# Modulated layer norm, selective state scan and routed expert network, batched

A Trainium2 kernel in raw Bass, and a series of changes to it. Each change is traced through the code, then its result is given.

The kernel processes 8 batches of 512 tokens with 128 features: a modulated layer norm, projections, a 3-tap convolution, a 16-state scan, a second layer norm and three expert networks. A prologue normalises, projects and convolves every batch. The function `step` then pipelines five stages over the batches, with 8 scan units of 2 states each per step and steps 3 to 6 inside a hardware loop. The tensor engine fills the eight PSUM banks, Activation evaluates functions and evacuates, Vector scans and combines, Pool adds units and forms small statistics, and the sync engine stores each batch. Every order between engines, and most orders inside one engine, is set by an explicit semaphore count.

## The inputs

The reference program's inputs, by name, type and shape:

~~~text
L0_attn_x: float32 [8, 512, 128]
L0_attn_W_in: float32 [256, 128]
L0_attn_conv_w: float32 [128, 3]
L0_attn_W_x: float32 [96, 128]
L0_attn_W_dt: float32 [128, 64]
L0_attn_b_dt: float32 [128]
L0_attn_A_log: float32 [128, 16]
L0_attn_D_param: float32 [128]
L0_attn_W_C: float32 [128, 16]
L0_attn_W_out: float32 [128, 128]
L0_ffn_gate_w: float32 [2, 128]
L0_ffn_w1: float32 [2, 128, 512]
L0_ffn_b1: float32 [2, 512]
L0_ffn_w2: float32 [2, 512, 128]
L0_ffn_b2: float32 [2, 128]
L0_ffn_sw1: float32 [128, 512]
L0_ffn_sb1: float32 [512]
L0_ffn_sw2: float32 [512, 128]
L0_ffn_sb2: float32 [128]
L0_c: float32 [8, 128]
L0_wmod: float32 [128, 768]
~~~

## The kernel

This version passes the check below.

~~~python
from contextlib import ExitStack
import numpy as np
import concourse.bass as bass
from concourse import mybir
FP32 = mybir.dt.float32
FP32R = mybir.dt.float32r
BF16 = mybir.dt.bfloat16
ALU = mybir.AluOpType
ACT = mybir.ActivationFunctionType
AX = mybir.AxisListType.X
BATCH, T, D = 8, 512, 128
STATES, RANK, HIDDEN, EXPERTS = 16, 64, 512, 2
NETS = EXPERTS + 1
CHUNKS = T // 128
HCH = HIDDEN // 128
TILES = NETS * HCH
PER_UNIT = 2
UNITS = STATES // PER_UNIT
ADDS = UNITS - 1
HALF = 32
LN_EPS, DT_EPS, GATE_FLOOR = 1e-5, 1e-5, 0.25
RING = 4
G_RING = 3
COLS = {}
_at = 0
for _name, _n in (("conv", 3), ("b_dt", 1), ("a_log", STATES), ("d", 1), ("b1", TILES), ("b2", NETS),
                  ("c", BATCH), ("gate", EXPERTS)):
    COLS[_name] = (_at, _at + _n)
    _at += _n
N_COLS = _at
SLOT_TILES = [list(range(-(-TILES * k // UNITS), -(-TILES * (k + 1) // UNITS))) for k in range(UNITS)]
MISC_ORDER = [("mask", -2), ("c", -1), ("o", -1), ("b", 1), ("x2t", -1), ("dt", 1), ("xn2t", -1), ("gate", -1)]
def adaln_kernel(nc, x, xT, cols, wsq, wmod, wlow, w1, w2, sel, ident, outT):
    ctx = ExitStack()
    with ctx:
        def sb(name, shape, dt=FP32):
            return ctx.enter_context(nc.sbuf_tensor(name, shape, dt))
        def sem(name):
            return ctx.enter_context(nc.semaphore(name))
        cols_sb = sb("cols_sb", [128, N_COLS])
        wsq_sb = sb("wsq_sb", [128, 4 * D])
        wmod_sb = sb("wmod_sb", [128, 6 * D])
        wlow_sb = sb("wlow_sb", [RANK, 4 * D])
        w1_sb = sb("w1_sb", [128, NETS, HIDDEN])
        w2_sb = sb("w2_sb", [128, NETS, HCH, D])
        sel_in = sb("sel_in", [128, STATES])
        ident_sb = sb("ident_sb", [128, 128])
        ident_bf = sb("ident_bf", [128, 128], BF16)
        sel_sb = sb("sel_sb", [128, STATES, 128], FP32R)
        m_dt = sb("m_dt", [128, D])
        m_c = sb("m_c", [128, D])
        a_pos = sb("a_pos", [128, STATES])
        a_neg = sb("a_neg", [128, STATES])
        b2_sum = sb("b2_sum", [128, 1])
        b2_gb = sb("b2_gb", [128, BATCH])
        c_silu = sb("c_silu", [128, BATCH])
        mod = sb("mod", [128, 6, BATCH])
        g_sign = sb("g_sign", [128, 2, BATCH])
        g_size = sb("g_size", [128, 2, BATCH])
        ones_col = sb("ones_col", [128, 1])
        half_neg = sb("half_neg", [128, BATCH * CHUNKS])
        eps_row = sb("eps_row", [128, CHUNKS])
        minus_row = sb("minus_row", [128, CHUNKS])
        def col(name, i=0, n=1):
            return cols_sb[:, COLS[name][0] + i:COLS[name][0] + i + n]
        w_xc, w_z = wsq_sb[:, 0:D], wsq_sb[:, D:2 * D]
        w_out = wsq_sb[:, 2 * D:3 * D]
        w_b = wsq_sb[:, 3 * D:4 * D]
        x_res = sb("x_res", [128, BATCH * T])
        xs_all = sb("xs_all", [128, BATCH * T])
        zs_all = sb("zs_all", [128, BATCH * T])
        dt_two = sb("dt_two", [128, 2, T])
        u_two = sb("u_two", [128, 2, T])
        b_two = sb("b_two", [128, 2, T], FP32R)
        x_tok = sb("x_tok", [128, BATCH, CHUNKS, D])
        a_stats = sb("a_stats", [128, BATCH * CHUNKS, 6])
        a_mean = sb("a_mean", [128, BATCH * CHUNKS])
        a_diff = sb("a_diff", [128, BATCH * CHUNKS])
        a_var = sb("a_var", [128, BATCH * CHUNKS])
        a_rstd = sb("a_rstd", [128, BATCH * CHUNKS])
        x_norm = sb("x_norm", [128, 2, CHUNKS, D])
        h1 = sb("h1", [128, 2, T])
        conv = sb("conv", [128, 2, T])
        y_sb, attn = h1[:, 0], h1[:, 1]
        x2_norm, x2_tok = x_norm[:, 0], x_tok[:, 0]
        a_ring = sb("a_ring", [128, RING, PER_UNIT, T])
        s_ring = sb("s_ring", [128, RING, PER_UNIT, T])
        s_acc = sb("s_acc", [128, PER_UNIT, T])
        s_sum = sb("s_sum", [128, T])
        dt_abs = sb("dt_abs", [128, T])
        dt_log = sb("dt_log", [128, T])
        dt_pos = sb("dt_pos", [128, T])
        x2 = sb("x2", [128, CHUNKS, 128])
        b_stats = sb("b_stats", [128, CHUNKS, 6])
        b_mv = sb("b_mv", [128, CHUNKS, 2])
        b_var = sb("b_var", [128, CHUNKS])
        b_rstd = sb("b_rstd", [128, CHUNKS])
        neg_mean = sb("neg_mean", [128, CHUNKS])
        b_shift = sb("b_shift", [128, CHUNKS])
        h2 = sb("h2", [128, NETS, T])
        g_max = sb("g_max", [128, CHUNKS])
        g_sub = sb("g_sub", [128, CHUNKS, EXPERTS])
        g_exp = sb("g_exp", [128, CHUNKS, EXPERTS])
        g_den = sb("g_den", [128, CHUNKS])
        g_inv = sb("g_inv", [128, CHUNKS])
        g_prob = sb("g_prob", [128, CHUNKS, EXPERTS])
        g_first = sb("g_first", [128, CHUNKS], BF16)
        g_ring = sb("g_ring", [128, G_RING, T])
        out_sb = sb("out_sb", [128, T])
        bank = ctx.enter_context(nc.psum_tensor("bank", [128, 8, 512], FP32))
        misc = bank[:, 7, :]
        net_out = bank[:, 6, :]
        ld_cols, ld_wsq, ld_wmod, ld_wlow = sem("ld_cols"), sem("ld_wsq"), sem("ld_wmod"), sem("ld_wlow")
        ld_w1, ld_w2, ld_sel, ld_ident, ld_xT = sem("ld_w1"), sem("ld_w2"), sem("ld_sel"), sem("ld_ident"), sem("ld_xT")
        ld_x = [sem("ld_x_0"), sem("ld_x_1"), sem("ld_x_2_3"), sem("ld_x_rest")]
        consts_set, sel_done, ident_done, cond_done = sem("consts_set"), sem("sel_done"), sem("ident_done"), sem("cond_done")
        mod_mm, low_mm, mod_done, low_done = sem("mod_mm"), sem("low_mm"), sem("mod_done"), sem("low_done")
        a_exp_done, a_done, mod_step = sem("a_exp_done"), sem("a_done"), sem("mod_step")
        a_stats_done, a_sum_done = sem("a_stats_done"), sem("a_sum_done")
        a_rstd_done = sem("a_rstd_done")
        a_norm_done, a_xt_done, a_h_done = sem("a_norm_done"), sem("a_xt_done"), sem("a_h_done")
        xc_mm, z_mm, conv_mid, conv_done = sem("xc_mm"), sem("z_mm"), sem("conv_mid"), sem("conv_done")
        zs_done, xs_done = sem("zs_done"), sem("xs_done")
        b_mm, b_hi, b_lo, dt_mm = sem("b_mm"), sem("b_hi"), sem("b_lo"), sem("dt_mm")
        dt_act, dt_relu, dt_done, u_done = sem("dt_act"), sem("dt_relu"), sem("dt_done"), sem("u_done")
        b_cast, decay_done, bu_done, scan_done = sem("b_cast"), sem("decay_done"), sem("bu_done"), sem("scan_done")
        units_added, sum_done = sem("units_added"), sem("sum_done")
        c_mm, cs_done, y_done, o_mm, attn_done, x2_done = (sem("c_mm"), sem("cs_done"), sem("y_done"), sem("o_mm"),
                                                           sem("attn_done"), sem("x2_done"))
        x2t_mm, b_stats_done, b_mv_done = sem("x2t_mm"), sem("b_stats_done"), sem("b_mv_done")
        x2_tok_done = sem("x2_tok_done")
        b_var_done, b_rstd_done, b_norm_done = sem("b_var_done"), sem("b_rstd_done"), sem("b_norm_done")
        x2b_done, xn2t_mm, h2_done = sem("x2b_done"), sem("xn2t_mm"), sem("h2_done")
        gate_mm, gate_dve, gate_exp = sem("gate_mm"), sem("gate_dve"), sem("gate_exp")
        mask_mm, first_done, second_done = sem("mask_mm"), sem("first_done"), sem("second_done")
        hid_mm, hid_done, net_mm = sem("hid_mm"), sem("hid_done"), sem("net_mm")
        out_done, stored = sem("out_done"), sem("stored")
        MISC_FREED = {"b": (b_lo, 1, 1), "gate": (gate_dve, 6, 2), "c": (cs_done, 1, 1), "o": (attn_done, 1, 1),
                      "mask": (first_done, 1, 1), "dt": (dt_act, 3, 1), "x2t": (x2_tok_done, 1, 1),
                      "xn2t": (h2_done, 1, 1)}
        def seq(tile, b):
            return tile[:, bass.ds(b * T, T)]
        def settled(eng):
            eng.wait_ge(consts_set, 5)
        def units_released(i, k):
            k -= RING
            if k < 0:
                i, k = i - 1, k + UNITS
            return ADDS * i + max(k, 1)
        def stages(i):
            if not isinstance(i, int):
                return dict.fromkeys(("prepare", "scan", "mix", "experts", "finish"), True)
            return {n: 0 <= i + o < BATCH for n, o in
                    (("prepare", 1), ("scan", 0), ("mix", -1), ("experts", -2), ("finish", -3))}
        FIRST_LOOPED, END_LOOPED = 3, BATCH - 1
        GROUPS = [(0, 1), (1, 2), (2, 4), (4, BATCH)]
        def run_steps(eng, step):
            for i in range(FIRST_LOOPED):
                step(i, i % 2)
            with eng.Fori(0, (END_LOOPED - FIRST_LOOPED) // 2) as q:
                for half in range(2):
                    step(FIRST_LOOPED + half + 2 * q, (FIRST_LOOPED + half) % 2)
            for i in range(END_LOOPED, BATCH + 3):
                step(i, i % 2)
        block = ctx.enter_context(nc.Block())
        @block.sync
        def _(sp):
            x_v = x.rearrange("b (c p) d -> p b c d", p=128)
            for (first, end), loaded in zip(GROUPS, ld_x):
                sp.dma_start(x_tok[:, first:end], x_v[:, first:end]).then_inc(loaded, 16)
                if first == 0:
                    sp.dma_start(ident_sb[:], ident).then_inc(ld_ident, 16)
                    sp.dma_start(wsq_sb[:], wsq).then_inc(ld_wsq, 16)
            sp.dma_start(wlow_sb[:], wlow).then_inc(ld_wlow, 16)
            sp.dma_start(sel_in[:], sel).then_inc(ld_sel, 16)
            sp.dma_start(x_res[:], xT).then_inc(ld_xT, 16)
            sp.dma_start(w1_sb[:], w1).then_inc(ld_w1, 16)
            sp.dma_start(w2_sb[:], w2).then_inc(ld_w2, 16)
            with sp.Fori(0, BATCH) as b:
                sp.wait_ge(out_done, b + 1)
                sp.dma_start(outT[:, bass.ds(b * T, T)], out_sb[:]).then_inc(stored, 16)
            sp.wait_ge(stored, 16 * BATCH)
        @block.tensor
        def _(pe):
            pe.wait_ge(ld_wmod, 16)
            pe.wait_ge(cond_done, 1)
            for m in range(6):
                last = nc.tensor.matmul(bank[:, 2, m * BATCH:(m + 1) * BATCH], wmod_sb[:, m * D:(m + 1) * D], c_silu[:],
                                        start=True, stop=True)
            last.then_inc(mod_mm, 1)
            def transposes(b, par):
                pe.wait_ge(a_norm_done, CHUNKS * b + CHUNKS)
                if not isinstance(b, int) or b >= 2:
                    pe.wait_ge(a_h_done, b - 1)
                for c in range(CHUNKS):
                    last = nc.tensor.transpose(bank[:, 4 + par, c * 128:(c + 1) * 128], x_norm[:, par, c], ident_sb[:])
                last.then_inc(a_xt_done, 1)
            def project(b, par):
                pe.wait_ge(a_h_done, b + 1)
                if not isinstance(b, int) or b >= 2:
                    pe.wait_ge(conv_done, 2 * b - 2)
                nc.tensor.matmul(bank[:, 6 + par], w_xc, h1[:, par], start=True, stop=True).then_inc(xc_mm, 1)
                if not isinstance(b, int) or b >= 2:
                    pe.wait_ge(zs_done, b - 1)
                nc.tensor.matmul(bank[:, par], w_z, h1[:, par], start=True, stop=True).then_inc(z_mm, 1)
            pe.wait_ge(ld_ident, 16)
            transposes(0, 0)
            pe.wait_ge(ld_wlow, 16)
            nc.tensor.matmul(bank[:, 3, 0:D], wlow_sb[:, 0:D], wlow_sb[:, D:2 * D], start=True, stop=True)
            nc.tensor.matmul(bank[:, 3, D:2 * D], wlow_sb[:, 2 * D:3 * D], wlow_sb[:, 3 * D:4 * D],
                             start=True, stop=True).then_inc(low_mm, 1)
            pe.wait_ge(ld_wsq, 16)
            transposes(1, 1)
            project(0, 0)
            with pe.Fori(0, BATCH // 2 - 1) as q:
                b = 2 * q + 1
                transposes(b + 1, 0)
                project(b, 1)
                transposes(b + 2, 1)
                project(b + 1, 0)
            project(BATCH - 1, 1)
            pe.wait_ge(mod_done, 1)
            pe.wait_ge(low_done, 2)
            pe.wait_ge(xs_done, 1)
            nc.tensor.matmul(bank[:, 2], w_b, seq(xs_all, 0), start=True, stop=True).then_inc(b_mm, 1)
            nc.tensor.matmul(bank[:, 3], m_dt[:], seq(xs_all, 0), start=True, stop=True).then_inc(dt_mm, 1)
            pe.wait_ge(zs_done, BATCH)
            pe.wait_ge(dt_relu, 1)
            pe.wait_ge(dt_act, 1)
            pe.wait_ge(sel_done, 1)
            pe.wait_ge(ident_done, 1)
            pe.wait_ge(ld_w1, 16)
            pe.wait_ge(ld_w2, 16)
            def misc_free(user, i):
                names = [n for n, _ in MISC_ORDER]
                at = names.index(user)
                if isinstance(i, int):
                    for n, (name, o) in enumerate(MISC_ORDER):
                        done = min(max(i + o + (n < at), 0), BATCH)
                        if done and name != user:
                            s, per, read = MISC_FREED[name]
                            pe.wait_ge(s, per * (done - 1) + read)
                else:
                    name, o = MISC_ORDER[at - 1]
                    s, per, read = MISC_FREED[name]
                    pe.wait_ge(s, per * (i + o - (at == 0)) + read)
            def step(i, par):
                on = stages(i)
                p, j, f = i + 1, i - 1, i - 2
                def hidden(t):
                    if t == 0:
                        pe.wait_ge(h2_done, f + 1)
                    if t == HCH:
                        pe.wait_ge(first_done, f + 1)
                    if t == 2 * HCH:
                        pe.wait_ge(second_done, f + 1)
                    n = TILES * f + t - 1
                    if not isinstance(f, int) or n > 0:
                        pe.wait_ge(hid_done, n)
                    e, m = divmod(t, HCH)
                    nc.tensor.matmul(bank[:, 4 + t % 2], w1_sb[:, e, m * 128:(m + 1) * 128], h2[:, e],
                                     start=True, stop=True).then_inc(hid_mm, 1)
                def output(t):
                    e, m = divmod(t, HCH)
                    if t == 0 and (not isinstance(f, int) or f > 0):
                        pe.wait_ge(out_done, f)
                    pe.wait_ge(hid_done, TILES * f + t + 1)
                    nc.tensor.matmul(net_out, w2_sb[:, e, m], g_ring[:, t % G_RING],
                                     start=(t == 0), stop=(t == TILES - 1)).then_inc(net_mm, 1)
                def experts_tiles(k):
                    for t in SLOT_TILES[k]:
                        hidden(t)
                        if t:
                            output(t - 1)
                    if k == UNITS - 1:
                        output(TILES - 1)
                for k in range(UNITS):
                    if on["scan"]:
                        if k == 0:
                            pe.wait_ge(b_lo, i + 1)
                        n = UNITS * i + k - 1
                        if not isinstance(i, int) or n > 0:
                            pe.wait_ge(scan_done, n)
                        for s in range(PER_UNIT):
                            last = nc.tensor.matmul(bank[:, PER_UNIT * (k % 2) + s], sel_sb[:, PER_UNIT * k + s],
                                                    b_two[:, par], start=True, stop=True)
                        last.then_inc(b_cast, 1)
                    if k == 0 and on["experts"]:
                        misc_free("mask", i)
                        pe.wait_ge(gate_dve, 6 * f + 6)
                        for c in range(CHUNKS):
                            last = nc.tensor.matmul(misc[:, c * 128:(c + 1) * 128],
                                                    g_first[:, c:c + 1].to_broadcast([128, 128]), ident_bf[:],
                                                    start=True, stop=True)
                        last.then_inc(mask_mm, 1)
                    if k == 1 and on["mix"]:
                        misc_free("c", i)
                        nc.tensor.matmul(misc, m_c[:], seq(xs_all, j), start=True, stop=True).then_inc(c_mm, 1)
                    if k == 2 and on["mix"]:
                        misc_free("o", i)
                        pe.wait_ge(y_done, j + 1)
                        nc.tensor.matmul(misc, w_out, y_sb, start=True, stop=True).then_inc(o_mm, 1)
                    if k == 3 and on["prepare"]:
                        if isinstance(i, int) and i == 0:
                            pe.wait_ge(conv_done, 2 * BATCH)
                            pe.wait_ge(xs_done, BATCH)
                        misc_free("b", i)
                        nc.tensor.matmul(misc, w_b, seq(xs_all, p), start=True, stop=True).then_inc(b_mm, 1)
                    if k == 4 and on["mix"]:
                        misc_free("x2t", i)
                        pe.wait_ge(x2_done, j + 1)
                        for c in range(CHUNKS):
                            last = nc.tensor.transpose(misc[:, c * 128:(c + 1) * 128], x2[:, c], ident_sb[:])
                        last.then_inc(x2t_mm, 1)
                    if k == 5 and on["prepare"]:
                        misc_free("dt", i)
                        nc.tensor.matmul(misc, m_dt[:], seq(xs_all, p), start=True, stop=True).then_inc(dt_mm, 1)
                    if k == 6 and on["mix"]:
                        misc_free("xn2t", i)
                        pe.wait_ge(b_norm_done, CHUNKS * j + CHUNKS)
                        for c in range(CHUNKS):
                            last = nc.tensor.transpose(misc[:, c * 128:(c + 1) * 128], x2_norm[:, c], ident_sb[:])
                        last.then_inc(xn2t_mm, 1)
                    if k == 7 and on["mix"]:
                        misc_free("gate", i)
                        for c in range(CHUNKS):
                            last = nc.tensor.matmul(misc[:, EXPERTS * c:EXPERTS * (c + 1)], h2[:, 0, c * 128:(c + 1) * 128],
                                                    col("gate", 0, EXPERTS), start=True, stop=True)
                        last.then_inc(gate_mm, 1)
                    if on["experts"]:
                        experts_tiles(k)
            run_steps(pe, step)
        @block.scalar
        def _(act):
            act.dma_start(cols_sb[:], cols).then_inc(ld_cols, 16)
            act.dma_start(wmod_sb[:], wmod).then_inc(ld_wmod, 16)
            act.wait_ge(ld_cols, 16)
            nc.scalar.activation(c_silu[:], col("c", 0, BATCH), ACT.Silu).then_inc(cond_done, 1)
            def modulate(b, par):
                act.wait_ge(a_xt_done, b + 1)
                if not isinstance(b, int) or b >= 2:
                    act.wait_ge(z_mm, b - 1)
                settled(act)
                nc.scalar.activation(h1[:, par], bank[:, 4 + par], ACT.Identity, bias=mod[:, 0, bass.ds(b, 1)],
                                     scale=mod[:, 1, bass.ds(b, 1)]).then_inc(a_h_done, 1)
            def middle_tap_and_z(b, par):
                act.wait_ge(xc_mm, b + 1)
                if not isinstance(b, int) or b >= 2:
                    act.wait_ge(xs_done, b - 1)
                nc.scalar.activation(conv[:, par], bank[:, 6 + par], ACT.Copy, scale=col("conv", 1)).then_inc(conv_mid, 1)
                act.wait_ge(z_mm, b + 1)
                settled(act)
                nc.scalar.activation(seq(zs_all, b), bank[:, par], ACT.Silu).then_inc(zs_done, 1)
            def silu_conv(b, par):
                act.wait_ge(conv_done, 2 * b + 2)
                settled(act)
                nc.scalar.activation(seq(xs_all, b), conv[:, par], ACT.Silu).then_inc(xs_done, 1)
            def split_b(p, par, projected):
                act.wait_ge(b_mm, p + 1)
                nc.scalar.activation(b_two[:, par], projected, ACT.Copy).then_inc(b_hi, 1)
            def dt_parts(p, projected):
                act.wait_ge(dt_mm, p + 1)
                if not isinstance(p, int) or p > 0:
                    act.wait_ge(dt_done, p)
                nc.scalar.activation(dt_pos[:], projected, ACT.Relu, bias=col("b_dt")).then_inc(dt_relu, 1)
                nc.scalar.activation(dt_abs[:], projected, ACT.Abs, bias=col("b_dt")).then_inc(dt_act, 1)
            def dt_logarithm(p):
                act.wait_ge(dt_act, 3 * p + 1)
                nc.scalar.activation(dt_abs[:], dt_abs[:], ACT.Exp, scale=-1.0).then_inc(dt_act, 1)
                act.wait_ge(dt_act, 3 * p + 2)
                nc.scalar.activation(dt_log[:], dt_abs[:], ACT.Ln, bias=ones_col[:]).then_inc(dt_act, 1)
            def decays(i, k, par):
                if k == 0:
                    act.wait_ge(dt_done, i + 1)
                n = UNITS * i + k - RING + 1
                if not isinstance(i, int) or n > 0:
                    act.wait_ge(scan_done, n)
                for s in range(PER_UNIT):
                    n = PER_UNIT * k + s
                    last = nc.scalar.activation(a_ring[:, k % RING, s, 1:T], dt_two[:, par, 1:T], ACT.Exp,
                                                scale=a_neg[:, n:n + 1])
                last.then_inc(decay_done, 1)
            act.wait_ge(mod_done, 1)
            modulate(0, 0)
            modulate(1, 1)
            middle_tap_and_z(0, 0)
            with act.Fori(0, BATCH // 2 - 1) as q:
                b = 2 * q + 1
                modulate(b + 1, 0)
                middle_tap_and_z(b, 1)
                silu_conv(b - 1, 0)
                modulate(b + 2, 1)
                middle_tap_and_z(b + 1, 0)
                silu_conv(b, 1)
            middle_tap_and_z(BATCH - 1, 1)
            silu_conv(BATCH - 2, 0)
            split_b(0, 0, bank[:, 2])
            dt_parts(0, bank[:, 3])
            silu_conv(BATCH - 1, 1)
            nc.scalar.preload_act_table_set("natural_log_exp_and_others")
            dt_logarithm(0)
            nc.scalar.activation(a_pos[:], col("a_log", 0, STATES), ACT.Exp).then_inc(a_exp_done, 1)
            act.wait_ge(a_exp_done, 1)
            nc.scalar.activation(a_neg[:], a_pos[:], ACT.Copy, scale=-1.0).then_inc(a_done, 1)
            act.wait_ge(a_done, 1)
            act.wait_ge(consts_set, 5)
            decays(0, 0, 0)
            def step(i, par):
                on = stages(i)
                p, j, f = i + 1, i - 1, i - 2
                for k in range(UNITS):
                    if k == 3 and on["prepare"]:
                        split_b(p, 1 - par, misc)
                    if k == 4 and on["mix"]:
                        act.wait_ge(x2t_mm, j + 1)
                        if not isinstance(j, int) or j > 0:
                            act.wait_ge(b_norm_done, CHUNKS * j)
                        nc.scalar.activation(x2_tok.rearrange("p c d -> p (c d)"), misc, ACT.Copy).then_inc(x2_tok_done, 1)
                        act.wait_ge(x2_done, j + 1)
                        settled(act)
                        nc.scalar.activation(seq(x_res, j), x2[:].rearrange("p c t -> p (c t)"), ACT.Identity,
                                             bias=b2_gb[:, bass.ds(j, 1)]).then_inc(x2b_done, 1)
                    if k == 5 and on["mix"]:
                        act.wait_ge(b_rstd_done, 2 * j + 2)
                        for c in range(CHUNKS):
                            nc.scalar.activation(x2_norm[:, c], x2_tok[:, c], ACT.Identity, bias=b_shift[:, c:c + 1],
                                                 scale=b_rstd[:, c:c + 1]).then_inc(b_norm_done, 1)
                    if k == 5 and on["prepare"]:
                        dt_parts(p, misc)
                    if k == 6 and on["mix"]:
                        act.wait_ge(xn2t_mm, j + 1)
                        if not isinstance(j, int) or j > 0:
                            act.wait_ge(second_done, j)
                            act.wait_ge(hid_mm, TILES * (j - 1) + HCH)
                        settled(act)
                        nc.scalar.activation(h2[:, 0], misc, ACT.Identity, bias=mod[:, 3, bass.ds(j, 1)],
                                             scale=mod[:, 4, bass.ds(j, 1)]).then_inc(h2_done, 1)
                    if k == 7 and on["mix"]:
                        act.wait_ge(gate_dve, 6 * j + 2)
                        nc.scalar.activation(g_exp[:], g_sub[:], ACT.Exp).then_inc(gate_exp, 1)
                    if on["experts"]:
                        for t in SLOT_TILES[k]:
                            act.wait_ge(hid_mm, TILES * f + t + 1)
                            n = TILES * f + t - G_RING + 1
                            if not isinstance(f, int) or n > 0:
                                act.wait_ge(net_mm, n)
                            nc.scalar.activation(g_ring[:, t % G_RING], bank[:, 4 + t % 2], ACT.Relu,
                                                 bias=col("b1", t)).then_inc(hid_done, 1)
                    if k == 5 and on["prepare"]:
                        dt_logarithm(p)
                    if k < UNITS - 1 and on["scan"]:
                        decays(i, k + 1, par)
                    if k == UNITS - 1 and on["prepare"]:
                        decays(p, 0, 1 - par)
            run_steps(act, step)
        @block.vector
        def _(dve):
            nc.vector.memset(ones_col[:], 1.0).then_inc(consts_set, 1)
            nc.vector.memset(half_neg[:], -0.5).then_inc(consts_set, 1)
            nc.vector.memset(a_ring[:, :, :, 0:1], 0.0).then_inc(consts_set, 1)
            nc.vector.memset(eps_row[:], LN_EPS).then_inc(consts_set, 1)
            nc.vector.memset(minus_row[:], -1.0).then_inc(consts_set, 1)
            def statistics(n):
                first, end = GROUPS[n]
                dve.wait_ge(ld_x[n], 16)
                for b in range(first, end):
                    for c in range(CHUNKS):
                        last = nc.vector.bn_stats(a_stats[:, CHUNKS * b + c], x_tok[:, b, c])
                last.then_inc(a_stats_done, 1)
                g = slice(CHUNKS * first, CHUNKS * end)
                even, odd = a_stats[:, g, 0:3], a_stats[:, g, 3:6]
                dve.wait_ge(a_stats_done, n + 1)
                nc.vector.tensor_tensor(a_mean[:, g], even[:, :, 1], odd[:, :, 1], ALU.add)
                nc.vector.tensor_tensor(a_diff[:, g], even[:, :, 1], odd[:, :, 1], ALU.subtract)
                nc.vector.tensor_tensor(a_var[:, g], even[:, :, 2], odd[:, :, 2], ALU.add).then_inc(a_sum_done, 1)
                dve.wait_ge(a_sum_done, 3 * n + 1)
                nc.vector.tensor_scalar(a_mean[:, g], a_mean[:, g], 0.5, None, ALU.mult)
                nc.vector.tensor_scalar(a_var[:, g], a_var[:, g], 1.0 / D, LN_EPS, ALU.mult, ALU.add)
                nc.vector.scalar_tensor_tensor(a_diff[:, g], a_diff[:, g], 0.25, a_diff[:, g],
                                               ALU.mult, ALU.mult).then_inc(a_sum_done, 1)
                dve.wait_ge(a_sum_done, 3 * n + 2)
                nc.vector.tensor_tensor(a_var[:, g], a_var[:, g], a_diff[:, g], ALU.add).then_inc(a_sum_done, 1)
            def normalise(b, par):
                if not isinstance(b, int) or b >= 2:
                    dve.wait_ge(a_xt_done, b - 1)
                for c in range(CHUNKS):
                    stat = bass.ds(b * CHUNKS + c, 1)
                    nc.vector.tensor_scalar(x_norm[:, par, c], x_tok[:, bass.ds(b, 1), c], a_mean[:, stat],
                                            a_rstd[:, stat], ALU.subtract, ALU.mult).then_inc(a_norm_done, 1)
            def convolve(b, par):
                xc = bank[:, 6 + par]
                dve.wait_ge(conv_mid, b + 1)
                nc.vector.scalar_tensor_tensor(conv[:, par, 1:T], xc[:, 0:T - 1], col("conv", 0), conv[:, par, 1:T],
                                               ALU.mult, ALU.add).then_inc(conv_done, 1)
                dve.wait_ge(conv_done, 2 * b + 1)
                nc.vector.scalar_tensor_tensor(conv[:, par, 0:T - 1], xc[:, 1:T], col("conv", 2), conv[:, par, 0:T - 1],
                                               ALU.mult, ALU.add).then_inc(conv_done, 1)
            def b_low(p, par, projected):
                dve.wait_ge(b_hi, p + 1)
                low = b_two[HALF:2 * HALF, par]
                nc.vector.tensor_tensor(low, projected[HALF:2 * HALF], low, ALU.subtract).then_inc(b_lo, 1)
            def dt_sum(p, par):
                dve.wait_ge(dt_relu, p + 1)
                dve.wait_ge(dt_act, 3 * p + 3)
                nc.vector.scalar_tensor_tensor(dt_two[:, par], dt_log[:], DT_EPS, dt_pos[:],
                                               ALU.add, ALU.add).then_inc(dt_done, 1)
            statistics(0)
            statistics(1)
            dve.wait_ge(mod_mm, 1)
            mps = bank[:, 2, 0:6 * BATCH].rearrange("p (m b) -> p m b", b=BATCH)
            nc.vector.tensor_copy(mod[:], mps).then_inc(mod_step, 1)
            nc.vector.tensor_tensor(b2_sum[:], col("b2", 0), col("b2", 1), ALU.add).then_inc(mod_step, 1)
            dve.wait_ge(mod_step, 2)
            gates, scales = mod[:, 2:6:3], mod[:, 1:5:3]
            nc.vector.tensor_scalar(scales, scales, 1.0, None, ALU.add).then_inc(mod_step, 1)
            nc.vector.tensor_scalar(g_sign[:], gates, 0.0, 2.0, ALU.is_ge, ALU.mult).then_inc(mod_step, 1)
            nc.vector.tensor_scalar(g_size[:], gates, -1.0, GATE_FLOOR, ALU.mult, ALU.max).then_inc(mod_step, 1)
            nc.vector.tensor_tensor(b2_sum[:], b2_sum[:], col("b2", 2), ALU.add).then_inc(mod_step, 1)
            dve.wait_ge(mod_step, 6)
            nc.vector.tensor_tensor(g_size[:], gates, g_size[:], ALU.max).then_inc(mod_step, 1)
            dve.wait_ge(mod_step, 7)
            nc.vector.scalar_tensor_tensor(gates, g_sign[:], -1.0, g_size[:], ALU.add, ALU.mult).then_inc(mod_step, 1)
            dve.wait_ge(mod_step, 8)
            nc.vector.tensor_scalar(b2_gb[:], mod[:, 5], b2_sum[:], None, ALU.mult).then_inc(mod_done, 1)
            dve.wait_ge(a_rstd_done, 2)
            normalise(0, 0)
            normalise(1, 1)
            statistics(2)
            dve.wait_ge(low_mm, 1)
            nc.vector.tensor_copy(m_dt[:], bank[:, 3, 0:D]).then_inc(low_done, 1)
            nc.vector.tensor_copy(m_c[:], bank[:, 3, D:2 * D]).then_inc(low_done, 1)
            dve.wait_ge(ld_ident, 16)
            nc.vector.tensor_copy(ident_bf[:], ident_sb[:]).then_inc(ident_done, 1)
            statistics(3)
            dve.wait_ge(a_rstd_done, 3)
            normalise(2, 0)
            convolve(0, 0)
            normalise(3, 1)
            convolve(1, 1)
            dve.wait_ge(a_rstd_done, 4)
            with dve.Fori(1, BATCH // 2 - 1) as q:
                for half in range(2):
                    normalise(2 * q + half + 2, half)
                    convolve(2 * q + half, half)
            convolve(BATCH - 2, 0)
            convolve(BATCH - 1, 1)
            b_low(0, 0, bank[:, 2])
            dt_sum(0, 0)
            def step(i, par):
                on = stages(i)
                p, j, f, w = i + 1, i - 1, i - 2, i - 3
                for k in range(UNITS):
                    pair = bank[:, PER_UNIT * (k % 2):PER_UNIT * (k % 2) + PER_UNIT]
                    if on["scan"]:
                        if k == 0:
                            dve.wait_ge(u_done, i + 1)
                        dve.wait_ge(b_cast, UNITS * i + k + 1)
                        u_rep = u_two[:, par].unsqueeze(1).to_broadcast([128, PER_UNIT, T])
                        nc.vector.tensor_tensor(pair, pair, u_rep, ALU.mult).then_inc(bu_done, 1)
                    if k == 0 and on["experts"]:
                        dve.wait_ge(mask_mm, f + 1)
                        nc.vector.tensor_tensor(h2[:, 1], misc, h2[:, 0], ALU.mult).then_inc(first_done, 1)
                    if k == 0 and on["finish"]:
                        dve.wait_ge(net_mm, TILES * w + TILES)
                        dve.wait_ge(x2b_done, w + 1)
                        if not isinstance(w, int) or w > 0:
                            dve.wait_ge(stored, 16 * w)
                        nc.vector.scalar_tensor_tensor(out_sb[:], net_out, mod[:, 5, bass.ds(w, 1)], seq(x_res, w),
                                                       ALU.mult, ALU.add).then_inc(out_done, 1)
                    if k == 1 and on["mix"]:
                        dve.wait_ge(c_mm, j + 1)
                        dve.wait_ge(sum_done, j + 1)
                        nc.vector.tensor_tensor(y_sb, misc, s_sum[:], ALU.mult).then_inc(cs_done, 1)
                        dve.wait_ge(cs_done, j + 1)
                        nc.vector.scalar_tensor_tensor(y_sb, seq(xs_all, j), col("d"), y_sb,
                                                       ALU.mult, ALU.add).then_inc(y_done, 1)
                    if k == 2 and on["mix"]:
                        dve.wait_ge(o_mm, j + 1)
                        nc.vector.scalar_tensor_tensor(attn, misc, mod[:, 2, bass.ds(j, 1)], seq(zs_all, j),
                                                       ALU.mult, ALU.mult).then_inc(attn_done, 1)
                    if k == 3 and on["prepare"]:
                        b_low(p, 1 - par, misc)
                    if k == 4 and on["mix"]:
                        dve.wait_ge(x2_tok_done, j + 1)
                        for c in range(CHUNKS):
                            nc.vector.bn_stats(b_stats[:, c], x2_tok[:, c]).then_inc(b_stats_done, 1)
                        dve.wait_ge(b_stats_done, CHUNKS * j + CHUNKS)
                    if k == 6 and on["prepare"]:
                        dt_sum(p, 1 - par)
                    if k == 7 and on["mix"]:
                        scores = misc[:, 0:EXPERTS * CHUNKS].rearrange("p (c e) -> p c e", e=EXPERTS)
                        dve.wait_ge(gate_mm, j + 1)
                        nc.vector.tensor_reduce(g_max[:], scores, AX, ALU.max).then_inc(gate_dve, 1)
                        dve.wait_ge(gate_dve, 6 * j + 1)
                        nc.vector.tensor_tensor(g_sub[:], scores, g_max[:].unsqueeze(2).to_broadcast([128, CHUNKS, EXPERTS]),
                                                ALU.subtract).then_inc(gate_dve, 1)
                    if on["scan"]:
                        dve.wait_ge(bu_done, UNITS * i + k + 1)
                        dve.wait_ge(decay_done, UNITS * i + k + 1)
                        n = units_released(i, k)
                        if not isinstance(i, int) or UNITS * i + k >= RING:
                            dve.wait_ge(units_added, n)
                        nc.vector.tensor_tensor_scan(
                            s_ring[:, k % RING].rearrange("p s t -> p (s t)"),
                            a_ring[:, k % RING].rearrange("p s t -> p (s t)"),
                            pair.rearrange("p s t -> p (s t)"), 0.0, ALU.mult, ALU.add).then_inc(scan_done, 1)
                    if k == 4 and on["mix"]:
                        for c in range(CHUNKS):
                            nc.vector.bn_aggr(b_mv[:, c], b_stats[:, c]).then_inc(b_mv_done, 1)
                    if k == 7 and on["mix"]:
                        dve.wait_ge(gate_exp, j + 1)
                        nc.vector.tensor_reduce(g_den[:], g_exp[:], AX, ALU.add).then_inc(gate_dve, 1)
                        dve.wait_ge(gate_dve, 6 * j + 3)
                        nc.vector.reciprocal(g_inv[:], g_den[:]).then_inc(gate_dve, 1)
                        dve.wait_ge(gate_dve, 6 * j + 4)
                        nc.vector.tensor_tensor(g_prob[:], g_exp[:], g_inv[:].unsqueeze(2).to_broadcast([128, CHUNKS, EXPERTS]),
                                                ALU.mult).then_inc(gate_dve, 1)
                        dve.wait_ge(gate_dve, 6 * j + 5)
                        nc.vector.tensor_tensor(g_first[:], g_prob[:, :, 0], g_prob[:, :, 1], ALU.is_ge).then_inc(gate_dve, 1)
            run_steps(dve, step)
        @block.gpsimd
        def _(pool):
            pool.wait_ge(consts_set, 5)
            for n, (first, end) in enumerate(GROUPS):
                g = slice(CHUNKS * first, CHUNKS * end)
                pool.wait_ge(a_sum_done, 3 * n + 3)
                nc.gpsimd.tensor_tensor(a_rstd[:, g], a_var[:, g], half_neg[:, g], ALU.pow).then_inc(a_rstd_done, 1)
            def make_u(p, par):
                pool.wait_ge(dt_done, p + 1)
                nc.gpsimd.tensor_tensor(u_two[:, par], dt_two[:, par], seq(xs_all, p), ALU.mult).then_inc(u_done, 1)
            pool.wait_ge(ld_sel, 16)
            nc.gpsimd.tensor_copy(sel_sb[:], sel_in[:].unsqueeze(2).to_broadcast([128, STATES, 128])).then_inc(sel_done, 1)
            make_u(0, 0)
            pool.wait_ge(ld_xT, 16)
            def step(i, par):
                on = stages(i)
                p, j, f = i + 1, i - 1, i - 2
                for k in range(UNITS):
                    if k == 4 and on["mix"]:
                        pool.wait_ge(b_mv_done, CHUNKS * j + CHUNKS)
                        if not isinstance(j, int) or j > 0:
                            pool.wait_ge(b_norm_done, CHUNKS * j)
                        nc.gpsimd.tensor_tensor(b_var[:], b_mv[:, :, 1], eps_row[:], ALU.add)
                        nc.gpsimd.tensor_tensor(neg_mean[:], b_mv[:, :, 0], minus_row[:], ALU.mult).then_inc(b_var_done, 1)
                        pool.wait_ge(b_var_done, j + 1)
                        nc.gpsimd.tensor_tensor(b_rstd[:], b_var[:], half_neg[:, 0:CHUNKS], ALU.pow).then_inc(b_rstd_done, 1)
                        pool.wait_ge(b_rstd_done, 2 * j + 1)
                        nc.gpsimd.tensor_tensor(b_shift[:], neg_mean[:], b_rstd[:], ALU.mult).then_inc(b_rstd_done, 1)
                    if on["scan"] and k:
                        pool.wait_ge(scan_done, UNITS * i + k + 1)
                        n = ADDS * i + k - 1
                        if not isinstance(i, int) or n > 0:
                            pool.wait_ge(units_added, n)
                        if k == 1 and (not isinstance(i, int) or i > 0):
                            pool.wait_ge(sum_done, i)
                        into = s_ring[:, 0] if k == 1 else s_acc[:]
                        nc.gpsimd.tensor_tensor(s_acc[:], into, s_ring[:, k % RING], ALU.add).then_inc(units_added, 1)
                    if k == 2 and on["mix"]:
                        pool.wait_ge(attn_done, j + 1)
                        if not isinstance(j, int) or j > 0:
                            pool.wait_ge(x2b_done, j)
                        nc.gpsimd.tensor_tensor(x2[:].rearrange("p c t -> p (c t)"), attn, seq(x_res, j),
                                                ALU.add).then_inc(x2_done, 1)
                    if k == 0 and on["experts"]:
                        pool.wait_ge(first_done, f + 1)
                        nc.gpsimd.tensor_tensor(h2[:, 2], h2[:, 0], h2[:, 1], ALU.subtract).then_inc(second_done, 1)
                    if k == 6 and on["prepare"]:
                        make_u(p, 1 - par)
                if on["scan"]:
                    pool.wait_ge(units_added, ADDS * i + ADDS)
                    if not isinstance(i, int) or i > 0:
                        pool.wait_ge(cs_done, i)
                    nc.gpsimd.tensor_tensor(s_sum[:], s_acc[:, 0], s_acc[:, 1], ALU.add).then_inc(sum_done, 1)
            run_steps(pool, step)
def kernel(**inputs):
    import concourse.bacc as bacc
    from concourse.bass_utils import run_bass_kernel_spmd
    g = {k: np.asarray(v) for k, v in inputs.items()}
    def put(a):
        return np.ascontiguousarray(a)
    x = g["L0_attn_x"]
    w_x = g["L0_attn_W_x"]
    zeros = np.zeros((D, HALF - STATES), np.float32)
    b_rows = w_x[RANK:RANK + STATES].T
    w_c_pad = np.zeros((RANK, 2 * D), np.float32)
    w_c_pad[:STATES, :D] = w_x[RANK + STATES:]
    w_c_pad[:STATES, D:] = g["L0_attn_W_C"].T
    w1 = np.stack([g["L0_ffn_sw1"], *g["L0_ffn_w1"]], 1)
    w2 = np.stack([g["L0_ffn_sw2"], *g["L0_ffn_w2"]], 0)
    b1 = np.stack([g["L0_ffn_sb1"], *g["L0_ffn_b1"]], 0)
    b2 = np.stack([g["L0_ffn_sb2"], *g["L0_ffn_b2"]], 0)
    sel = np.zeros((128, STATES), np.float32)
    for n in range(STATES):
        sel[n, n] = sel[HALF + n, n] = 1.0
    arrays = {
        "x": x,
        "xT": x.reshape(BATCH * T, D).T,
        "cols": np.concatenate([g["L0_attn_conv_w"], g["L0_attn_b_dt"][:, None], g["L0_attn_A_log"],
                                g["L0_attn_D_param"][:, None], b1.reshape(TILES, 128).T, b2.T, g["L0_c"].T,
                                g["L0_ffn_gate_w"].T], 1),
        "wsq": np.concatenate([g["L0_attn_W_in"].T, g["L0_attn_W_out"].T, b_rows, zeros, b_rows, zeros,
                               np.zeros((D, 128 - 2 * HALF), np.float32)], 1),
        "wmod": g["L0_wmod"],
        "wlow": np.concatenate([w_x[:RANK], g["L0_attn_W_dt"].T, w_c_pad], 1),
        "w1": w1,
        "w2": w2.reshape(NETS, HCH, 128, D).transpose(2, 0, 1, 3),
        "sel": sel,
        "ident": np.eye(128, dtype=np.float32),
    }
    nc = bacc.Bacc("TRN2", target_bir_lowering=False, num_devices=1)
    arrays = {f"in_{k}": put(v) for k, v in arrays.items()}
    aps = [nc.dram_tensor(k, v.shape, mybir.dt.from_np(v.dtype), kind="ExternalInput").ap() for k, v in arrays.items()]
    outT = nc.dram_tensor("outT", (D, BATCH * T), FP32, kind="ExternalOutput").ap()
    adaln_kernel(nc, *aps, outT)
    r = run_bass_kernel_spmd(nc, [arrays], core_ids=[0])
    return put(r.results[0]["outT"].reshape(D, BATCH, T).transpose(1, 2, 0))
~~~

## The check

Each version is built for the chip and then run in the instruction-level simulator with its race detector on. The run must end, and the outputs must be finite and agree with the reference within bounds. A version can fail by a data race (a PSUM bank conflict among them), a semaphore race, a deadlock, NaN or inf, wrong values, a read of memory that it has not written, or a refusal by the build. The simulator fills memory that was never written with NaN and refuses most reads of bytes that still belong to an earlier tile.

## Change 1, to the kernel above

~~~diff
--- before.py
+++ after.py
@@ -620,7 +620,7 @@
             run_steps(dve, step)
         @block.gpsimd
         def _(pool):
-            pool.wait_ge(consts_set, 5)
+            pool.wait_ge(consts_set, 4)
             for n, (first, end) in enumerate(GROUPS):
                 g = slice(CHUNKS * first, CHUNKS * end)
                 pool.wait_ge(a_sum_done, 3 * n + 3)
~~~

The change lowers the Pool engine's opening wait on consts_set from 5 to 4, so it no longer counts all five Vector memsets. Two things are to be checked: whether the memset of minus_row is still ordered before Pool's first multiply into neg_mean reads it, and whether the memsets of half_neg and eps_row are among the four increments that the wait now counts.

`minus_row` is written by the fifth memset and read only by `nc.gpsimd.tensor_tensor(neg_mean[:], b_mv[:, :, 0], minus_row[:], ALU.mult)`. At j = 0 that multiply stands behind `b_mv_done` at 4. Vector posts those increments from `bn_aggr`, which it queues behind `dve.wait_ge(x2_tok_done, j + 1)`. Activation posts `x2_tok_done` from a copy issued after `modulate(0, 0)`, whose `settled(act)` waits for `consts_set` at 5. Only five increments exist, so this chain reaches Pool after the memset of `minus_row` has ended.

The memsets are issued in the order `ones_col`, `half_neg`, `a_ring`, `eps_row`, `minus_row`, with one increment each. The Trainium skill, page "PSUM — Partial Sum Buffer", calls Vector's queue strict FIFO, so a count of 4 covers the first four, `half_neg` and `eps_row` among them. The first `pow` also waits for `a_sum_done` at 3, posted by Vector work queued behind all five memsets. Each constant is written before Pool reads it.

Verdict: it passes the check.

Result: the version passed the check.

## Change 2, to the kernel above

~~~diff
--- before.py
+++ after.py
@@ -81,6 +81,7 @@
         x_norm = sb("x_norm", [128, 2, CHUNKS, D])
         h1 = sb("h1", [128, 2, T])
         conv = sb("conv", [128, 2, T])
+        dt_log, dt_pos = conv[:, 0], conv[:, 1]
         y_sb, attn = h1[:, 0], h1[:, 1]
         x2_norm, x2_tok = x_norm[:, 0], x_tok[:, 0]
         a_ring = sb("a_ring", [128, RING, PER_UNIT, T])
@@ -88,8 +89,6 @@
         s_acc = sb("s_acc", [128, PER_UNIT, T])
         s_sum = sb("s_sum", [128, T])
         dt_abs = sb("dt_abs", [128, T])
-        dt_log = sb("dt_log", [128, T])
-        dt_pos = sb("dt_pos", [128, T])
         x2 = sb("x2", [128, CHUNKS, 128])
         b_stats = sb("b_stats", [128, CHUNKS, 6])
         b_mv = sb("b_mv", [128, CHUNKS, 2])
@@ -362,13 +361,13 @@
                 act.wait_ge(dt_mm, p + 1)
                 if not isinstance(p, int) or p > 0:
                     act.wait_ge(dt_done, p)
-                nc.scalar.activation(dt_pos[:], projected, ACT.Relu, bias=col("b_dt")).then_inc(dt_relu, 1)
+                nc.scalar.activation(dt_pos, projected, ACT.Relu, bias=col("b_dt")).then_inc(dt_relu, 1)
                 nc.scalar.activation(dt_abs[:], projected, ACT.Abs, bias=col("b_dt")).then_inc(dt_act, 1)
             def dt_logarithm(p):
                 act.wait_ge(dt_act, 3 * p + 1)
                 nc.scalar.activation(dt_abs[:], dt_abs[:], ACT.Exp, scale=-1.0).then_inc(dt_act, 1)
                 act.wait_ge(dt_act, 3 * p + 2)
-                nc.scalar.activation(dt_log[:], dt_abs[:], ACT.Ln, bias=ones_col[:]).then_inc(dt_act, 1)
+                nc.scalar.activation(dt_log, dt_abs[:], ACT.Ln, bias=ones_col[:]).then_inc(dt_act, 1)
             def decays(i, k, par):
                 if k == 0:
                     act.wait_ge(dt_done, i + 1)
@@ -502,7 +501,7 @@
             def dt_sum(p, par):
                 dve.wait_ge(dt_relu, p + 1)
                 dve.wait_ge(dt_act, 3 * p + 3)
-                nc.vector.scalar_tensor_tensor(dt_two[:, par], dt_log[:], DT_EPS, dt_pos[:],
+                nc.vector.scalar_tensor_tensor(dt_two[:, par], dt_log, DT_EPS, dt_pos,
                                                ALU.add, ALU.add).then_inc(dt_done, 1)
             statistics(0)
             statistics(1)
~~~

The change drops the separate dt_log and dt_pos buffers and makes those names views of conv[:, 0] and conv[:, 1]. Two things are to be checked: whether every use of conv[:, 0] by convolve and silu_conv has ended before dt_logarithm(0) writes dt_log, and whether every use of conv[:, 1] has ended before the prologue's dt_parts call writes dt_pos.

`conv[:, 0]` serves the even batches, batch 6 last. `silu_conv(BATCH - 2, 0)` waits for `conv_done` at 14, so both updates of `convolve(6, 0)` have ended when it reads that half. `dt_log` is written behind `act.wait_ge(dt_act, 3 * p + 2)`, and that second increment comes from an Exp queued behind the read on Activation, a strict FIFO queue. This half is free.

`conv[:, 1]` serves the odd batches, batch 7 last. Activation's order is `middle_tap_and_z(BATCH - 1, 1)`, `silu_conv(BATCH - 2, 0)`, `split_b`, `dt_parts(0, bank[:, 3])`, then `silu_conv(BATCH - 1, 1)`. Between the Copy into `conv[:, par]` and the Relu into `dt_pos`, the waits are `z_mm` 8, `consts_set` 5, `conv_done` 14, `b_mm` 1 and `dt_mm` 1.

None depends on that Copy. Its `conv_mid` goes to `convolve(7, 1)`, whose `conv_done` 16 Activation awaits only in the later `silu_conv`. The Relu writes the same 512 columns unordered with the Copy, and batch 7's sum is overwritten before its read: a data race, with wrong data on a chip too.

Verdict: it fails with a data race.

Result: the version failed with a data race.

~~~text
RaceCondition: Single-core race (core 0)
WRITE(conv) without proper synchronization with prior op WRITE(conv) which is Activation instruction #32, but this WRITE is only synchronized with Activation instructions through #31.
Prior Instruction I-1242 : ACT Activation wait:S[xs_done]>=6 out=[dt.float32@conv_set+512:[[1024, 128], [1, 512]]] in=[dt.float32@bank_set+3584:[[4096, 128], [1, 512]], 0, dt.float32@cols_sb_set+1:[[46, 128], [1, 1]], 0] func=ActivationFunctionType.Copy  update:S[conv_mid]++1
Current Instruction I-1252 : ACT Activation wait:S[dt_mm]>=1 out=[dt.float32@conv_set+512:[[1024, 128], [1, 512]]] in=[dt.float32@bank_set+1536:[[4096, 128], [1, 512]], dt.float32@cols_sb_set+3:[[46, 128], [1, 1]], 1, 0] func=ActivationFunctionType.Relu  update:S[dt_relu]++1
~~~

## Change 3, to the kernel above

~~~diff
--- before.py
+++ after.py
@@ -640,12 +640,13 @@
                         pool.wait_ge(b_mv_done, CHUNKS * j + CHUNKS)
                         if not isinstance(j, int) or j > 0:
                             pool.wait_ge(b_norm_done, CHUNKS * j)
-                        nc.gpsimd.tensor_tensor(b_var[:], b_mv[:, :, 1], eps_row[:], ALU.add)
-                        nc.gpsimd.tensor_tensor(neg_mean[:], b_mv[:, :, 0], minus_row[:], ALU.mult).then_inc(b_var_done, 1)
+                        nc.gpsimd.tensor_tensor(b_var[:], b_mv[:, :, 1], eps_row[:], ALU.add).then_inc(b_var_done, 1)
                         pool.wait_ge(b_var_done, j + 1)
                         nc.gpsimd.tensor_tensor(b_rstd[:], b_var[:], half_neg[:, 0:CHUNKS], ALU.pow).then_inc(b_rstd_done, 1)
                         pool.wait_ge(b_rstd_done, 2 * j + 1)
-                        nc.gpsimd.tensor_tensor(b_shift[:], neg_mean[:], b_rstd[:], ALU.mult).then_inc(b_rstd_done, 1)
+                        settled(pool)
+                        nc.gpsimd.scalar_tensor_tensor(b_shift[:], b_mv[:, :, 0], -1.0, b_rstd[:],
+                                                       ALU.mult, ALU.mult).then_inc(b_rstd_done, 1)
                     if on["scan"] and k:
                         pool.wait_ge(scan_done, UNITS * i + k + 1)
                         n = ADDS * i + k - 1
~~~

The change removes Pool's multiply into neg_mean, moves the b_var_done increment to the b_var add, and forms b_shift with a gpsimd scalar_tensor_tensor reading b_mv after a settled wait. Two things are to be checked: whether b_mv[:, :, 0] keeps batch j's means until that later read has ended, and whether the build accepts scalar_tensor_tensor on the Pool engine.

`b_mv` is written by Vector's four `bn_aggr` per batch. For batch j + 1 they are queued behind a wait for `x2_tok_done` at j + 2. Activation posts that increment from a copy that waits for `b_norm_done` at 4(j + 1). Those normalisations wait for `b_rstd_done` at 2j + 2, which the new `b_shift` instruction of batch j itself posts. The means therefore stay in place until that read has ended. `b_var_done` still rises by one per batch, and `settled(pool)` repeats a count that Pool has already passed.

The new instruction is issued as `nc.gpsimd.scalar_tensor_tensor(b_shift[:], ...)`, which fixes it on Pool. Elsewhere the block under `@block.gpsimd` issues only `tensor_tensor` and `tensor_copy`, and all eight other `scalar_tensor_tensor` lines use `nc.vector`. The Trainium skill, page "VectorE: DVE Perf Modes", lists it among the Vector instructions.

It is an instruction of the Vector engine alone. `on["mix"]` first holds at i = 1, so the build meets the line there and refuses the program before anything runs.

Verdict: the build refuses it.

Result: the version was refused by the build.

~~~text
ValueError: I-3039: Engine Pool is invalid for TensorScalarPtr instruction. Must be DVE. A scalar_tensor_tensor runs only on the Vector engine (DVE), and the compiler refuses the program. Use nc.vector.scalar_tensor_tensor
  line 621, in adaln_kernel: @block.gpsimd
  line 675, in _: run_steps(pool, step)
  line 159, in run_steps: step(i, i % 2)
  line 648, in step: nc.gpsimd.scalar_tensor_tensor(b_shift[:], b_mv[:, :, 0], -1.0, b_rstd[:],
~~~

## Change 4, to the kernel above

~~~diff
--- before.py
+++ after.py
@@ -141,7 +141,7 @@
         def seq(tile, b):
             return tile[:, bass.ds(b * T, T)]
         def settled(eng):
-            eng.wait_ge(consts_set, 5)
+            eng.wait_ge(consts_set, 4)
         def units_released(i, k):
             k -= RING
             if k < 0:
~~~

The change lowers the consts_set count for which settled waits from 5 to 4, for every Activation instruction placed behind it. Two things are to be checked: whether ones_col is set before dt_logarithm(0) reads it, ahead of the explicit consts_set wait, and whether no instruction that relies on settled reads minus_row, the buffer of the fifth memset.

`ones_col` is the first of five memsets on Vector, each with one increment of `consts_set`. It is read by the Ln in `dt_logarithm(0)`, through `bias=ones_col[:]`. On Activation that Ln is queued behind `modulate(0, 0)`, whose `settled(act)` now waits for 4. Vector's queue is strict FIFO, so four increments are those of `ones_col`, `half_neg`, `a_ring` and `eps_row`. `modulate(0, 0)` is also behind `act.wait_ge(mod_done, 1)`, posted by Vector work queued after all the memsets. The Ln reads a written bias.

`settled` is called only with `act`, at five places. The instructions behind it read `bank` and `mod` in `modulate`, `bank[:, par]` for `zs_all`, `conv[:, par]` in `silu_conv`, `x2` and `b2_gb` for `x_res`, and `misc` and `mod` for `h2`. None names `minus_row`. Its single reader is Pool's multiply into `neg_mean`, and Pool keeps its own `pool.wait_ge(consts_set, 5)`. No read loses the order it needs.

Verdict: it passes the check.

Result: the version passed the check.
